# A change to a kernel

A Trainium2 kernel in raw Bass. Each change is traced through the code before it is run; then its result is given, and at the end why.

## The inputs

From the reference program:

~~~python
kernel_name = 'mk_hybrid_d1_jaxref_r8_26ca5f'
~~~

The reference program's inputs, by name, type and shape:

~~~text
L0_attn_a_x: float32 [16, 256, 128]
L0_attn_a_log_A_real: float32 [128, 64]
L0_attn_a_A_imag: float32 [128, 64]
L0_attn_a_C_re: float32 [128, 64]
L0_attn_a_C_im: float32 [128, 64]
L0_attn_a_log_dt: float32 [128]
L0_attn_a_D: float32 [128]
L0_attn_a_ln_w: float32 [128]
L0_attn_a_ln_b: float32 [128]
L0_attn_b_Wqkv: float32 [128, 384]
L0_attn_b_Wout: float32 [128, 128]
L0_ffn_gate_w: float32 [128, 8]
L0_ffn_gate_b: float32 [8]
L0_ffn_w1: float32 [8, 128, 512]
L0_ffn_b1: float32 [8, 512]
L0_ffn_w2: float32 [8, 512, 128]
L0_ffn_b2: float32 [8, 128]
L0_ffn_ws1: float32 [128, 512]
L0_ffn_bs1: float32 [512]
L0_ffn_ws2: float32 [512, 128]
L0_ffn_bs2: float32 [128]
~~~

## The kernel

This version passes the check below. Parts that the changes do not touch are left out, as marked.

~~~python
from contextlib import ExitStack
import numpy as np
import concourse.bass as bass
from concourse import mybir
ALU = mybir.AluOpType
ACT = mybir.ActivationFunctionType
AX = mybir.AxisListType
F32 = mybir.dt.float32
F16 = mybir.dt.float16
BF16 = mybir.dt.bfloat16
I32 = mybir.dt.int32
P = 128
D = 128
NB, SEQ = 16, 256
NT = NB * SEQ // P
TPB = SEQ // P
BANK = 512
EPS = 1e-5
NM = 64
LF = 16
NFFT = 2 * SEQ
NFT = NFFT // P
CB = BANK // D
NCG = NB // CB
ROUND = 12582912.0
TWO_PI_HI = 6.28125
TWO_PI_LO = 2 * np.pi - TWO_PI_HI
PI_IN = 3.1415925
NE, HID = 8, 512
NX = NE + 1
MT = HID // P
GT = BANK // P
NG = NT // GT
WS = 1024.0
UN = 8
SLOTS = 2 * NT + NE
ROW = 2 * D + 4
NH, HD = 16, 8
GH, HG = 4, 4
WQ = 64.0
LOGIT = WQ * WQ * HD ** 0.5
LOWEST = -3.0e38
ARENA = 22 * 1024 + 512
class Bag:
    pass
def norm_statistics(dve, link, stats, m):
    me, mo = stats[:, :, 1], stats[:, :, 4]
    se, so = stats[:, :, 2], stats[:, :, 5]
    dve.tensor_tensor(m.a, me, mo, ALU.add)
    dve.tensor_tensor(m.d, me, mo, ALU.subtract)
    link(dve.tensor_tensor(m.s, se, so, ALU.add))
    dve.tensor_scalar(m.mean, m.a, 0.5, None, ALU.mult)
    dve.tensor_tensor(m.q, m.d, m.d, ALU.mult)
    link(dve.tensor_scalar(m.s, m.s, 1.0 / D, EPS, ALU.mult, ALU.add))
    return dve.scalar_tensor_tensor(m.vareps, m.q, 0.25, m.s, ALU.mult, ALU.add)
def rows_of(buffer, first, last):
    m = Bag()
    m.a, m.d, m.s, m.q, m.mean, m.vareps, m.rstd, m.nmr = (buffer[:, i, first:last] for i in range(8))
    return m
def stage_semaphores(nc, ctx, prefix):
    taken = []
    def sem(name):
        taken.append(nc.alloc_semaphore(name=prefix + name))
        return taken[-1]
    def clear():
        nc.clear_and_free_semaphores(taken)
        nc.all_engine_barrier()
    ctx.callback(clear)
    return sem
def conv_stage(nc, t):
    with ExitStack() as ctx:
# ... lines 72 to 74 left out
        def carve(*shape):
            n = int(np.prod(shape))
            v = scratch[:, at[0]:at[0] + n]
            at[0] += n
            if len(shape) == 2:
                v = v.rearrange("p (a b) -> p a b", b=shape[1])
            if len(shape) == 3:
                v = v.rearrange("p (a b c) -> p a b c", b=shape[1], c=shape[2])
            return v
        FW = carve(TPB, NFFT)
        IV = carve(NFT, SEQ)
        PRM = carve(6, D)
        WLN = carve(2, D)
        OFF = carve(4)
        DCOL = carve(1)
        KEEP = carve(2)
        TMP = carve(24, D)
# ... lines 92 to 94 left out
        KCH = carve(SEQ)
        KLAG = carve(TPB, D)
        SPK = carve(4, 2, D)
        KDIG = PHR
        M4 = KQ.rearrange("p a h -> p (a h)").rearrange("p (k n) -> p k n", n=BANK)
        YS = scratch[:, mag_at:mag_at + 2 * NFT * BANK].rearrange("p (k n) -> p k n", n=BANK)
        RN = SINB.rearrange("p a h -> p (a h)").rearrange("p (k n) -> p k n", n=BANK)
        XN = t.XN
# ... lines 103 to 118 left out
        C_RE, C_IM, LAR, AIM, LDT, DT = 2, 3, 0, 1, 4, 5
        @block.sync
        def _(sp):
            sp.dma_start(PRM[:, 0:5, :], t.dram["params"].rearrange("k p h -> p k h")).then_inc(params_in, 16)
            sp.dma_start(OFF, t.dram["offsets"]).then_inc(params_in, 16)
            sp.dma_start(t.RES[:, 0:NT // 2, :], t.dram["x"].rearrange("b (t p) d -> p (b t) d", p=P)[:, 0:NT // 2, :]).then_inc(x_in, 16)
            sp.dma_start(FW, t.dram["fwd"].rearrange("t p f -> p t f")).then_inc(dct_in, 16)
            sp.dma_start(KEEP, t.dram["keep"]).then_inc(dct_in, 16)
            sp.wait_ge(empty_row, 2)
            for tag in "fg":
                sp.dma_start(t.dram["slots" + tag].rearrange("(s p) r -> p s r", p=P),
                             t.EMPTY.bitcast(I32).rearrange("p (o r) -> p o r", o=1).broadcast_to([P, SLOTS, ROW // 2])).then_inc(emptied, 16)
            sp.wait_ge(emptied, 32)
        @block.gpsimd
        def _(pool):
            def link(ins):
                link.n += 1
                ins.then_inc(pool_step, 1)
                pool.wait_ge(pool_step, link.n)
# ... lines 138 to 148 left out
            def sums(g, k):
                pool.wait_ge(prod_ready, 2 * g + k + 1)
                if g >= 2:
                    pool.wait_ge(inv_mm, 2 * (g - 1))
                ys = YS[:, NFT * (g % 2) + k, :]
                yi = YS[:, NFT * (g % 2) + 2 + k, :]
                nc.gpsimd.tensor_tensor(ys, M4[:, 0, :], M4[:, 1, :], ALU.subtract)
                nc.gpsimd.tensor_tensor(yi, M4[:, 2, :], M4[:, 3, :], ALU.add).then_inc(ys_ready, 1)
            def finish(g):
                s = slice(8 * g, 8 * g + 8)
                pool.wait_ge(r_var, g + 1)
                nc.gpsimd.tensor_tensor(m.rstd[:, s], m.vareps[:, s], t.MHALF[:, 0:8], ALU.pow).then_inc(r_rstd, 1)
                for tt in range(TPB):
                    pool.wait_ge(rn_ready, 2 * g + tt + 1)
                    rn = RN[:, 2 * (g % 2) + tt, :].rearrange("p (b h) -> p b h", h=D)
                    res = t.RES[:, 2 * CB * g + tt:2 * CB * (g + 1):2, :]
                    if g == 0 and tt == 0:
                        pool.wait_ge(ln_in, 48)
                    link(nc.gpsimd.tensor_tensor(rn, rn, WLN[:, 0:1, :].broadcast_to([P, CB, D]), ALU.mult))
# ... lines 168 to 176 left out
        def _(act):
# ... lines 178 to 208 left out
            for g in range(NCG):
                act.wait_ge(r_nmr, g + 1)
                for tt in range(TPB):
                    if g >= 2:
                        act.wait_ge(res_ready, 2 * (g - 2) + tt + 1)
# ... lines 214 to 220 left out
        def _(pe):
            def forward(g, k):
                n = 2 * g + k
                if n >= 2:
                    pe.wait_ge(prod_ready, n - 1)
                for i, ft in enumerate((k, 2 + k)):
                    for st in range(TPB):
                        ins = pe.matmul(ps[2 * (n % 2) + i], FW[:, st, P * ft:P * ft + P],
                                        XN[:, 2 * CB * g + st:2 * CB * (g + 1):2, :], start=(st == 0), stop=(st == TPB - 1))
                ins.then_inc(fwd_mm, 1)
            def inverse(g):
                pe.wait_ge(ys_ready, 2 * g + 2)
                for tt in range(TPB):
                    if g >= 1:
                        pe.wait_ge(rn_ready, 2 * (g - 1) + tt + 1)
                    for ft in range(NFT):
                        ins = pe.matmul(ps[6 + tt], IV[:, ft, P * tt:P * tt + P], YS[:, NFT * (g % 2) + ft, :],
                                        start=(ft == 0), stop=(ft == NFT - 1))
                    ins.then_inc(inv_mm, 1)
# ... lines 240 to 251 left out
            pe.wait_ge(kch_sb, 1)
            for i in range(TPB):
                ins = pe.transpose(ps[5][:, D * i:D * i + D], KCH[:, P * i:P * i + P], t.ID)
            ins.then_inc(klag_mm, 1)
            pe.wait_ge(klag_sb, 1)
            for ft in range(NFT):
                for st in range(TPB):
                    ins = pe.matmul(ps[4][:, D * ft:D * ft + D], FW[:, st, P * ft:P * ft + P], KLAG[:, st, :],
                                    start=(st == 0), stop=(st == TPB - 1))
            ins.then_inc(kf_mm, 1)
            pe.wait_ge(xn_ready, 1)
# ... lines 263 to 269 left out
        def _(dve):
            def link(ins):
                link.n += 1
                ins.then_inc(dve_step, 1)
                dve.wait_ge(dve_step, link.n)
            link.n = 0
            tt_, ts, stt = dve.tensor_tensor, dve.tensor_scalar, dve.scalar_tensor_tensor
            def turn_rest(phase, whole):
                link(ts(whole, phase, 1.0 / (2 * np.pi), ROUND, ALU.mult, ALU.add))
                link(ts(whole, whole, -ROUND, None, ALU.add))
                link(stt(phase, whole, -TWO_PI_HI, phase, ALU.mult, ALU.add))
                link(stt(phase, whole, -TWO_PI_LO, phase, ALU.mult, ALU.add))
                return ts(phase, phase, PI_IN, -PI_IN, ALU.min, ALU.max)
            EA, DTC = PRM[:, LAR, :], PRM[:, DT, :]
            AR, R1, R16, E1R, SN = (TMP[:, i, :] for i in (0, 1, 2, 3, 4))
            CS = TMP[:, 5, :]
# ... lines 286 to 305 left out
            CRE, CIM, AIMC = PRM[:, C_RE, :], PRM[:, C_IM, :], PRM[:, AIM, :]
            dve.wait_ge(mags, 1)
            dve.wait_ge(sines, 2)
            EXD = MAG2[:, 1, :]
# ... lines 310 to 352 left out
            FA, FB, FD = SPK[:, 0], SPK[:, 1], SPK[:, 2]
# ... lines 354 to 359 left out
            def wide(f):
                return f.rearrange("p (o h) -> p o h", o=1).broadcast_to([P, CB, D])
            def products(g, k):
                n = 2 * g + k
                dve.wait_ge(fwd_mm, n + 1)
                if n >= 1:
                    dve.wait_ge(ys_ready, n)
                re = ps[2 * (n % 2)].rearrange("p (b h) -> p b h", h=D)
                im = ps[2 * (n % 2) + 1].rearrange("p (b h) -> p b h", h=D)
                out = M4.rearrange("p k (b h) -> p k b h", h=D)
                tt_(out[:, 0], re, wide(FA[:, k, :]), ALU.mult)
                tt_(out[:, 1], im, wide(FB[:, k, :]), ALU.mult)
                tt_(out[:, 2], re, wide(FB[:, k, :]), ALU.mult)
                tt_(out[:, 3], im, wide(FD[:, k, :]), ALU.mult).then_inc(prod_ready, 1)
            def statistics(g):
                for tt in range(TPB):
                    dve.wait_ge(inv_mm, 2 * g + tt + 1)
                    for b in range(CB):
                        ins = dve.bn_stats(t.STATS[:, 4 * tt + b, :], ps[6 + tt][:, D * b:D * b + D])
                link(ins)
                mg = rows_of(t.NRM, NT + 8 * g, NT + 8 * g + 8)
                norm_statistics(dve, link, t.STATS[:, 0:8, :], mg).then_inc(r_var, 1)
                dve.wait_ge(r_rstd, g + 1)
                stt(mg.nmr, mg.mean, -1.0, mg.rstd, ALU.mult, ALU.mult).then_inc(r_nmr, 1)
# ... lines 384 to 389 left out
def weights_stage(nc, t):
    with ExitStack() as ctx:
        sem = stage_semaphores(nc, ctx, "w_")
        STG = t.arena[:, 0:4 * HID].rearrange("p (s n) -> p s n", n=HID)
# ... lines 394 to 403 left out
        BROW = t.arena[0:2, 4096:4096 + NE * HID]
# ... lines 405 to 407 left out
        def slot(i):
            v = STG[:, i % 4, 0:jobs[i][3]]
            return v.rearrange("p (m d) -> p m d", d=D) if len(jobs[i][1].shape) == 3 else v
        @block.sync
        def _(sp):
# ... lines 413 to 425 left out
        def _(pool):
            nc.gpsimd.memset(t.B1P, 0.0).then_inc(fixed, 1)
            nc.gpsimd.memset(t.ONES16, 1.0).then_inc(fixed, 1)
            nc.gpsimd.memset(t.BEFORE, 1.0).then_inc(fixed, 1)
            pool.wait_ge(fixed, 3)
            nc.gpsimd.affine_select(out=t.BEFORE, in_=t.BEFORE, compare_op=ALU.is_gt, fill=0.0, base=0,
                                    pattern=[[1, P]], channel_multiplier=-1).then_inc(fixed, 1)
        @block.scalar
        def _(act):
            nc.scalar.activation(t.ID16, t.ID, ACT.Copy)
            act.wait_ge(b1_in, 32)
            act.wait_ge(fixed, 1)
            nc.scalar.activation(BROW, BROW, ACT.Copy, scale=WS).then_inc(b1_scaled, 1)
            act.wait_ge(b1_scaled, 1)
            nc.scalar.activation(t.B1P[0:2], BROW.rearrange("p (e n) -> p e n", n=HID), ACT.Copy).then_inc(b1_high, 1)
            for i, job in enumerate(jobs):
                act.wait_ge(loaded[i % 4], 16 * (i // 4 + 1))
                nc.scalar.activation(job[1], slot(i), ACT.Copy, scale=job[4]).then_inc(high, 1)
        @block.vector
        def _(dve):
            dve.wait_ge(b1_high, 1)
            dve.scalar_tensor_tensor(t.B1P[0:2], t.B1P[0:2], t.LOW[0:2, 2:3], BROW.rearrange("p (e n) -> p e n", n=HID),
                                     ALU.mult, ALU.add).then_inc(b1_low, 1)
            for i, job in enumerate(jobs):
                dve.wait_ge(high, i + 1)
                dve.scalar_tensor_tensor(job[2], slot(i), job[4], job[1], ALU.mult, ALU.subtract).then_inc(low, 1)
# ... lines 452 to 459 left out
        def _(pool):
            pool.wait_ge(var, 1)
            nc.gpsimd.tensor_tensor(m.rstd, m.vareps, t.MHALF[:, 0:NT], ALU.pow).then_inc(rstd, 1)
        @block.tensor
        def _(pe):
            for g in range(NG):
                pe.wait_ge(xn, g + 1)
                if g >= 4:
                    pe.wait_ge(low, g - 3)
                for j in range(GT):
                    ins = pe.transpose(t.psum[g % 4][:, P * j:P * j + P], t.XN[:, GT * g + j, :], t.ID)
                ins.then_inc(turned, 1)
        @block.scalar
        def _(act):
            for g in range(NG):
                act.wait_ge(turned, g + 1)
                nc.scalar.activation(t.XTH[:, BANK * g:BANK * (g + 1)], t.psum[g % 4], ACT.Copy).then_inc(high, 1)
        @block.vector
        def _(dve):
            def link(ins):
                link.n += 1
                ins.then_inc(dve_step, 1)
                dve.wait_ge(dve_step, link.n)
# ... lines 483 to 497 left out
def route_stage(nc, t, tag):
    with ExitStack() as ctx:
# ... lines 500 to 506 left out
        CHOSEN = at[:, base:base + n // 2].bitcast(F16).rearrange("p (e t) -> p e t", t=NT)
        INC, POS, TEMP = (at[:, base + n * i:base + n * (i + 1)].rearrange("p (e t) -> p e t", t=NT) for i in range(1, 4))
        ONE = at[:, base + 4 * n:base + 5 * n]
        E8 = at[:, base + 5 * n:base + 5 * n + 8 * NE].rearrange("p (k e) -> p k e", e=NE)
        LASTS, COUNT, TILES, UPTO, SHIFT = (E8[:, i, :] for i in range(5))
        PK = at[:, base + 5 * n + 64:base + 5 * n + 64 + NT]
        CMP = at[0:1, base + 6 * n:base + 6 * n + SLOTS * NE].rearrange("p (s e) -> p s e", e=NE)
        EIDF = at[0:1, base + 6 * n + SLOTS * NE:base + 6 * n + SLOTS * (NE + 1)]
        ROWI, ROWF = t.ROWS.bitcast(I32), t.ROWS.bitcast(F32)
        L, EQ, V, O1, O2 = (at[:, i * n:(i + 1) * n].rearrange("p (t e) -> p t e", e=NE) for i in range(5))
        S = at[:, 5 * n:5 * n + 8 * NT].rearrange("p (k t) -> p k t", t=NT)
        M1, M2, MV, GAP, DEN = (S[:, i, :] for i in range(5))
        CT = at[0:NX, 2048:2048 + NT * P]
        block = ctx.enter_context(nc.Block())
        def wide(v):
            return v.rearrange("p (t o) -> p t o", o=1).broadcast_to([P, NT, NE])
# ... lines 523 to 547 left out
        def _(pool):
            nc.gpsimd.iota(ROWI[:, :, ROW // 2 - 2], pattern=[[P, NT]], base=0, channel_multiplier=1).then_inc(iotas, 1)
            pool.wait_ge(iotas, 1)
        @block.scalar
        def _(act):
            nc.scalar.activation(t.ROWS[:, :, 0:D], t.XN, ACT.Copy).then_inc(row_high, 1)
            act.wait_ge(gap, 1)
            nc.scalar.activation(GAP, GAP, ACT.Exp).then_inc(ratio, 1)
            for g in range(NG):
                act.wait_ge(turned, g + 1)
                nc.scalar.activation(CT[:, BANK * g:BANK * (g + 1)], t.psum[g % 2][0:NX, :], ACT.Copy).then_inc(combt, 1)
        @block.vector
        def _(dve):
            def link(ins):
                link.n += 1
                ins.then_inc(dve_step, 1)
                dve.wait_ge(dve_step, link.n)
# ... lines 565 to 567 left out
            def first_of_largest(out, logits, largest):
                link(dve.tensor_reduce(largest, logits, AX.X, ALU.max))
                link(tt(EQ, logits, wide(largest), ALU.is_equal))
                link(tt(V, EQ, rank, ALU.mult))
                link(dve.tensor_reduce(MV, V, AX.X, ALU.max))
                link(tt(out, V, wide(MV), ALU.is_equal))
# ... lines 574 to 629 left out
def shared_stage(nc, t, tag):
    with ExitStack() as ctx:
# ... lines 632 to 634 left out
        HF = t.arena[:, 0:2 * MT * BANK].rearrange("p (s m n) -> p s m n", m=MT, n=BANK)
        H16 = t.arena[:, 2 * MT * BANK:4 * MT * BANK].bitcast(F16).rearrange("p (s k m n) -> p s k m n", s=2, k=2, m=MT)
        e = NE
        BIAS = t.B1[:, e, :]
        ROWI, ROWF = t.ROWS.bitcast(I32), t.ROWS.bitcast(F32)
# ... lines 640 to 642 left out
        def _(pool):
            xs = t.dram["slots" + tag]
            for k in range(2):
                for i in range(NT):
                    nc.gpsimd.indirect_dma_start(xs, bass.IndirectOffsetOnAxis(ap=t.PLACE[:, k, i:i + 1], axis=0),
                                                 ROWI[:, i, :], None).then_inc(sent, 16)
                pool.wait_ge(sent, 16 * NT * (k + 1))
                if k == 0:
                    nc.gpsimd.iota(ROWI[:, :, ROW // 2 - 2], pattern=[[P, NT]], base=NT * P,
                                   channel_multiplier=1).then_inc(second, 1)
                    nc.gpsimd.tensor_copy(ROWF[:, :, ROW // 2 - 1], t.WEIGHT2).then_inc(second, 1)
                    pool.wait_ge(second, 2)
        @block.tensor
        def _(pe):
            def up(g):
                for m in range(MT):
                    pe.wait_ge(hidden, MT * g + m + 1)
                    ms, xs = slice(P * m, P * m + P), slice(BANK * g, BANK * (g + 1))
                    pe.matmul(t.psum[m], t.W1H[:, e, ms], t.XTH[:, xs], start=True, stop=False)
                    pe.matmul(t.psum[m], t.W1H[:, e, ms], t.XTL[:, xs], start=False, stop=False)
                    pe.matmul(t.psum[m], t.W1L[:, e, ms], t.XTH[:, xs], start=False, stop=True).then_inc(up_mm, 1)
            def down(g):
                pe.wait_ge(split, g + 3)
                pe.wait_ge(merged, g + 1)
                for j in range(GT):
                    out = t.psum[4 + g % 2][:, D * j:D * j + D]
                    for m in range(MT):
                        js = slice(P * j, P * j + P)
                        hh, hl = H16[:, g % 2, 0, m, js], H16[:, g % 2, 1, m, js]
                        pe.matmul(out, hh, t.W2H[:, e, m, :], start=(m == 0), stop=False)
                        pe.matmul(out, hh, t.W2L[:, e, m, :], start=False, stop=False)
                        ins = pe.matmul(out, hl, t.W2H[:, e, m, :], start=False, stop=(m == MT - 1))
                ins.then_inc(down_mm, 1)
# ... lines 676 to 681 left out
        def _(act):
            nc.scalar.activation(HF[0:1, 0, 0, 0:1], t.MHALF[0:1, 0:1], ACT.Gelu).then_inc(primed, 1)
            act.wait_ge(primed, 1)
            act.sem_inc(hidden, MT)
            for g in range(NG):
                act.wait_ge(split, g + 1)
                for m in range(MT):
                    act.wait_ge(up_mm, MT * g + m + 1)
                    nc.scalar.activation(HF[:, g % 2, m, :], t.psum[m], ACT.Gelu,
                                         bias=BIAS[:, m:m + 1], scale=1.0 / WS).then_inc(hidden, 1)
# ... lines 692 to 696 left out
            def split_step(g):
                s = g
                dve.wait_ge(down_mm, s + 1)
                dve.wait_ge(hidden, MT * s + 2 * MT)
                dve.tensor_copy(H16[:, g % 2, 0], HF[:, g % 2]).then_inc(high, 1)
                dve.wait_ge(high, s + 1)
                dve.tensor_tensor(H16[:, g % 2, 1], HF[:, g % 2], H16[:, g % 2, 0], ALU.subtract).then_inc(split, 1)
            def merge_step(g):
                dve.wait_ge(down_mm, g + 3)
                for j in range(GT):
                    res = t.RES[:, GT * g + j, :]
                    ins = dve.scalar_tensor_tensor(res, t.psum[4 + g % 2][:, D * j:D * j + D],
                                                   t.COMBE[:, e, GT * g + j:GT * g + j + 1], res, ALU.mult, ALU.add)
                ins.then_inc(merged, 1)
# ... lines 711 to 715 left out
def routed_stage(nc, t, tag):
    with ExitStack() as ctx:
        sem = stage_semaphores(nc, ctx, f"s{tag}_")
        at = [0]
        def carve(dt, *shape):
            n = int(np.prod(shape))
            words = n if dt == F32 else n // 2
            v = t.arena[:, at[0]:at[0] + words]
            at[0] += words
            v = v if dt == F32 else v.bitcast(dt)
            names = "abcde"[:len(shape)]
            if len(shape) > 1:
                v = v.rearrange(f"p ({' '.join(names)}) -> p {' '.join(names)}", **dict(zip(names, shape)))
            return v
        SLOT = [carve(F16, ROW) for _ in range(UN)]
        XST = [carve(F16, 2, P) for _ in range(2)]
        HF = [carve(F32, MT, P) for _ in range(2)]
        H16 = [carve(F16, 2, MT, P) for _ in range(4)]
        Y = [carve(F32, D) for _ in range(4)]
        BACK = [carve(F32, 2, NT // 4, D) for _ in range(2)]
# ... lines 736 to 742 left out
        def after(eng, s, n):
            if not (isinstance(n, int) and n <= 0):
                eng.wait_ge(s, n)
        def rounds(eng, body):
            body(0, True, False)
            with eng.Fori(1, SLOTS // UN - 1) as k:
                body(k, False, False)
            body(SLOTS // UN - 1, False, True)
        def written(k, i):
            return k * (16 * UN // 4) + 16 * (i // 4 + 1)
        @block.sync
        def _(sp):
            tiles = xs.rearrange("(s p) r -> s p r", p=P)
            def body(k, first, last):
                for i in range(UN):
                    after(sp, y_out[i % 4], written(k, i) - 16 * (UN // 4))
                    sp.dma_start(SLOT[i].bitcast(I32), tiles[k * UN + i]).then_inc(slot_in[i], 16)
# ... lines 760 to 769 left out
        def _(pool):
            def body(k, first, last):
                for i in range(UN):
                    after(pool, gated, k * UN + i)
                    after(pool, y_set, k * UN + i + 1)
                    nc.gpsimd.tensor_tensor(t.GATE[:, 0:1], t.MHALF[:, 0:1], t.MHALF[:, 0:1], ALU.add).then_inc(gated, 1)
                    target = SLOT[i].bitcast(I32)[:, ROW // 2 - 2:ROW // 2 - 1]
                    nc.gpsimd.indirect_dma_start(yo, bass.IndirectOffsetOnAxis(ap=target, axis=0), Y[i % 4], None,
                                                 bounds_check=2 * NT * P - 1, oob_is_err=False).then_inc(y_out[i % 4], 16)
            rounds(pool, body)
        @block.tensor
        def _(pe):
            def turn(k, i):
                n = k * UN + i
                after(pe, slot_in[i], 16 * k + 16)
                after(pe, xt_set, n - 1)
                for part in range(2):
                    ins = pe.transpose(ps[i % 2].bitcast(F16)[:, P * part:P * part + P],
                                       SLOT[i][:, P * part:P * part + P], t.ID16)
                ins.then_inc(turned, 1)
            def up(k, i, e):
                n = k * UN + i
                after(pe, xt_set, n + 1)
                after(pe, hidden, n - 1)
                bank = ps[2 + i % 2]
                for m in range(MT):
                    out, ms = bank[:, P * m:P * m + P], slice(P * m, P * m + P)
                    pe.matmul(out, t.B1P[:, e, ms], t.ONES16, start=True, stop=False)
                    pe.matmul(out, t.W1H[:, e, ms], XST[i % 2][:, 0], start=False, stop=False)
                    pe.matmul(out, t.W1H[:, e, ms], XST[i % 2][:, 1], start=False, stop=False)
                    ins = pe.matmul(out, t.W1L[:, e, ms], XST[i % 2][:, 0], start=False, stop=True)
                ins.then_inc(up_mm, 1)
            def down(k, i, e):
                n = k * UN + i
                after(pe, split, n + 1)
                after(pe, y_set, n - 1)
                out = ps[4 + i % 2][:, 0:D]
                for m in range(MT):
                    hh, hl = H16[i % 4][:, 0, m], H16[i % 4][:, 1, m]
                    pe.matmul(out, hh, t.W2H[:, e, m, :], start=(m == 0), stop=False)
                    pe.matmul(out, hh, t.W2L[:, e, m, :], start=False, stop=False)
                    ins = pe.matmul(out, hl, t.W2H[:, e, m, :], start=False, stop=(m == MT - 1))
                ins.then_inc(down_mm, 1)
            def expert_values(k, table):
                regs = [pe.alloc_register(f"{tag}{table}{i}_{counter()}") for i in range(UN)]
                pe.load(regs, t.EID[0:1, table, k, :])
                return [pe.snap(r, min_val=0, max_val=NE - 1) for r in regs]
            names = [0]
            def counter():
                names[0] += 1
                return names[0]
            def body(k, first, last):
                mine = expert_values(k, 0)
                late = expert_values(k, 1)
                if first:
                    turn(0, 0)
                for i in range(UN):
                    if not (last and i == UN - 1):
                        turn(k if i < UN - 1 else k + 1, (i + 1) % UN)
                    up(k, i, mine[i])
                    if not (first and i < 2):
                        down(k, i - 2, late[i])
                if last:
# ... lines 833 to 836 left out
        def _(act):
            def take(k, i):
                n = k * UN + i
                after(act, turned, n + 1)
                after(act, up_mm, n - 1)
                nc.scalar.activation(XST[i % 2], ps[i % 2].bitcast(F16)[:, 0:2 * P].rearrange("p (k n) -> p k n", n=P),
                                     ACT.Copy).then_inc(xt_set, 1)
            def body(k, first, last):
                if first:
                    take(0, 0)
                for i in range(UN):
                    n = k * UN + i
                    if not (last and i == UN - 1):
                        take(k if i < UN - 1 else k + 1, (i + 1) % UN)
                    after(act, up_mm, n + 1)
                    after(act, split, n - 1)
                    nc.scalar.activation(HF[i % 2], ps[2 + i % 2].rearrange("p (m n) -> p m n", n=P), ACT.Gelu,
                                         scale=1.0 / WS).then_inc(hidden, 1)
# ... lines 855 to 857 left out
        def _(dve):
            def weigh(k, i):
                n = k * UN + i
                after(dve, down_mm, n + 1)
                after(dve, y_out[i % 4], written(k, i) - 16)
                j = i % UN
                dve.tensor_scalar(Y[i % 4], ps[4 + i % 2][:, 0:D], SLOT[j].bitcast(F32)[:, ROW // 2 - 1:ROW // 2],
                                  None, ALU.mult).then_inc(y_set, 1)
            def body(k, first, last):
                for i in range(UN):
                    n = k * UN + i
# ... lines 869 to 872 left out
                    dve.tensor_tensor(H16[i % 4][:, 1], HF[i % 2], H16[i % 4][:, 0], ALU.subtract).then_inc(split, 1)
                    if not (first and i < 2):
                        weigh(k, i - 2)
                if last:
# ... lines 877 to 886 left out
def attention_stage(nc, t):
    with ExitStack() as ctx:
        sem = stage_semaphores(nc, ctx, "a_")
        at = [0]
        def carve(dt, *shape):
            n = int(np.prod(shape))
            words = n if dt == F32 else n // 2
            v = t.arena[:, at[0]:at[0] + words]
            at[0] += words
            v = v if dt == F32 else v.bitcast(dt)
            names = "abcde"[:len(shape)]
            if len(shape) > 1:
                v = v.rearrange(f"p ({' '.join(names)}) -> p {' '.join(names)}", **dict(zip(names, shape)))
            return v
        QPAD = [carve(F16, HG, GH, SEQ) for _ in range(2)]
        KST = [carve(F16, HG, SEQ) for _ in range(2)]
        QST = carve(F16, HG, SEQ)
        HI = carve(F16, 2, SEQ)
        V32 = [carve(F32, TPB, NH, 32) for _ in range(2)]
        PR = [carve(F32, 3, BANK) for _ in range(2)]
        OT = [carve(F32, HG, SEQ) for _ in range(2)]
        ATT = carve(F32, TPB, D)
        ATH, ATL = carve(F16, SEQ), carve(F16, SEQ)
        MX = carve(F32, 2, TPB, GH, 2)
        M16 = carve(F16, 2, TPB, GH, 2, 2)
        MROW = [carve(F16, SEQ) for _ in range(2)]
        RC = carve(F32, TPB, NH)
        IDB, MASKB, MASKT = carve(BF16, P), carve(BF16, GH, P), carve(BF16, GH, P)
        ID16 = t.ID16
        CWF, CRF = carve(F32, 2 * HG, P), carve(F32, SEQ)
        CW, CR = carve(F16, 2 * HG, P), carve(F16, SEQ)
        LOWROW = t.LOW
        XH = t.XTH.rearrange("p (b n) -> p b n", n=SEQ)
        XL = t.XTL.rearrange("p (b n) -> p b n", n=SEQ)
        RESB = t.RES.rearrange("p (b t) d -> p b (t d)", t=TPB)
# ... lines 922 to 925 left out
            "proj", "v_mm", "hi", "parts", "vset", "m_mm", "m_red", "m16", "mt_mm", "mrow_set"))
        qpad_in, mrow_in = [sem(f"qpad_in{h}") for h in range(2)], [sem(f"mrow_in{h}") for h in range(2)]
        (st_mm, exps, av_mm, ot_set, ft_mm, att, fa_mm, att_hi, att_lo, fo_mm, added) = (sem(n) for n in (
            "st_mm", "exps", "av_mm", "ot_set", "ft_mm", "att", "fa_mm", "att_hi", "att_lo", "fo_mm", "added"))
        block = ctx.enter_context(nc.Block())
        def after(eng, s, n):
            if not (isinstance(n, int) and n <= 0):
                eng.wait_ge(s, n)
        def steps(body):
            def peeled(b):
                body(b, b % 2, (0 <= b < NB, -1 <= b < NB - 1, b < NB - 2, 1 <= b))
            return peeled, lambda b, q: body(b, q, (True, True, True, True))
        def pipeline(eng, body):
            peeled, full = steps(body)
            for b in range(-2, 2):
                peeled(b)
            with eng.Fori(0, (NB - 4) // 2) as k:
                for i in range(2):
                    full(2 * k + (2 + i), i)
            for b in range(NB - 2, NB + 1):
                peeled(b)
        @block.sync
        def _(sp):
            sp.dma_start(CWF[0:3], t.dram["cw"]).then_inc(consts_in, 16)
            sp.dma_start(CRF[0:3], t.dram["cr"]).then_inc(consts_in, 16)
            sp.wait_ge(ready, 1)
            def spread_q(c, r, h):
                after(sp, parts, 8 * c + 4 * h + 4)
                for g in range(GH):
                    q = slice(32 * g, 32 * g + 32)
                    sp.dma_start(QPAD[r][q, 2 * h:2 * h + 2, g, :], QST[q, 2 * h:2 * h + 2, :]).then_inc(qpad_in[h], 16)
            def spread_m(c, r, h):
                after(sp, mrow_set, 2 * c + h + 1)
                for g in range(GH):
                    for part in range(2):
                        row, src = 32 * g + 26 + part, 4 * g + 2 * part
                        sp.dma_start(QPAD[r][row:row + 1, 2 * h:2 * h + 2, g, :],
                                     MROW[h][src:src + 2, :]).then_inc(mrow_in[h], 16)
            def body(b, q, stages):
                second, first, projections, output = stages
                if second:
                    spread_m(b, q, 1)
                if projections:
                    spread_q(b + 2, q, 0)
                if first:
                    spread_m(b + 1, 1 - q, 0)
                if projections:
                    spread_q(b + 2, q, 1)
            pipeline(sp, body)
        @block.gpsimd
        def _(pool):
            for v in (QPAD[0], QPAD[1], V32[0], V32[1], IDB, MASKB, MASKT):
                nc.gpsimd.memset(v, 0.0).then_inc(cleared, 1)
            pool.wait_ge(cleared, 7)
            for v in V32:
                nc.gpsimd.memset(v[:, :, :, 8:9], 1.0).then_inc(masks, 1)
            nc.gpsimd.affine_select(out=IDB, in_=IDB, compare_op=ALU.not_equal, fill=1.0, base=0,
                                    pattern=[[-1, P]], channel_multiplier=1).then_inc(masks, 1)
            nc.gpsimd.affine_select(out=MASKB, in_=MASKB, compare_op=ALU.is_ge, fill=-1.0e30, base=0,
                                    pattern=[[0, GH], [-1, P]], channel_multiplier=1).then_inc(masks, 1)
            nc.gpsimd.affine_select(out=MASKT, in_=MASKT, compare_op=ALU.is_ge, fill=-1.0e30, base=0,
                                    pattern=[[0, GH], [1, P]], channel_multiplier=-1).then_inc(masks, 1)
        @block.tensor
        def _(pe):
            def project(c, G):
                for k in range(2):
                    out = ps[0][:, SEQ * k:SEQ * k + SEQ]
                    for i, (w, x) in enumerate(((t.QKWH, XH), (t.QKWH, XL), (t.QKWL, XH))):
                        pe.matmul(out, w[:, HG * k + G, :], x[:, c, :], start=(i == 0), stop=False)
                    ins = pe.matmul(out, CW[0:3, HG * k + G, :], CR[0:3, :], start=False, stop=True)
                ins.then_inc(proj, 1)
            def values(c):
                for tile in range(TPB):
                    js = slice(P * tile, P * tile + P)
                    for i, (x, w) in enumerate(((XH, t.VOWH), (XL, t.VOWH), (XH, t.VOWL))):
                        ins = pe.matmul(ps[0][:, js], x[:, c, js], w[:, 0:D], start=(i == 0), stop=(i == 2))
                ins.then_inc(v_mm, 1)
            def maxima(c, r, G):
                if G % 2 == 0:
                    after(pe, qpad_in[G // 2], 64 * c + 64)
                for k in range(3):
                    n = 3 * G + k
                    bank = ps[2 + n % 2]
                    after(pe, m_red, 12 * c + n - 1)
                    if k == 0:
                        pe.matmul(bank, IDB, MASKB.rearrange("p g n -> p (g n)"), start=True, stop=False)
                        for g in range(GH):
                            ins = pe.matmul(bank[:, P * g:P * g + P], QPAD[r][:, G, g, 0:P], KST[r][:, G, 0:P],
                                            start=False, stop=(g == GH - 1))
                    else:
                        out = bank.rearrange("p (h t n) -> p h t n", t=TPB, n=P)
                        pe.matmul(out[:, :, 1, :], IDB, MASKB[:, 0:2, :], start=True, stop=False, skip_group_check=True)
                        for h in range(2):
                            g = 2 * (k - 1) + h
                            for tile in range(TPB):
                                ins = pe.matmul(out[:, h, tile, :], QPAD[r][:, G, g, P:2 * P],
                                                KST[r][:, G, P * tile:P * tile + P], start=False,
                                                stop=(h == 1 and tile == 1), skip_group_check=True)
                    ins.then_inc(m_mm, 1)
            def turn_maxima(c, h):
                after(pe, m16, 2 * c + h + 1)
                for tile in range(TPB):
                    ins = pe.transpose(ps[0].bitcast(F16)[0:16, P * tile:P * tile + P],
                                       M16[:, h, tile].rearrange("p g c h -> p (g c h)"), ID16)
                ins.then_inc(mt_mm, 1)
            def scores(b, q, G):
                if G % 2 == 0:
                    after(pe, mrow_in[G // 2], 128 * b + 128)
                after(pe, exps, 4 * b + G)
                for a in range(2):
                    out = ps[5 + a].rearrange("p (h t n) -> p h t n", t=TPB, n=P)
                    pe.matmul(out[:, :, 0, :], IDB, MASKT[:, 0:2, :], start=True, stop=False, skip_group_check=True)
                    pe.matmul(ps[5 + a], KST[q][:, G, 0:P], QPAD[q][:, G, 2 * a:2 * a + 2, :], start=False, stop=True,
                              skip_group_check=True)
                pe.matmul(ps[7], IDB, MASKT.rearrange("p g n -> p (g n)"), start=True, stop=False)
                pe.matmul(ps[7], KST[q][:, G, P:2 * P], QPAD[q][:, G, :, P:2 * P], start=False, stop=True).then_inc(st_mm, 1)
            def weigh(b, q, G):
                after(pe, exps, 4 * b + G + 1)
                if G == 0:
                    after(pe, vset, b + 1)
                if G % 2 == 0:
                    after(pe, ot_set, 2 * b - 1 + G // 2)
                half = ps[4][:, SEQ * (G % 2):SEQ * (G % 2) + SEQ]
                for g in range(GH):
                    out = half[32 * g:32 * g + 32, :]
                    early = PR[G % 2][:, g // 2, SEQ * (g % 2):SEQ * (g % 2) + SEQ]
                    late = PR[G % 2][:, 2, P * g:P * g + P]
                    pe.matmul(out, V32[q][:, 0, 4 * G + g, :], early, start=True, stop=False)
                    ins = pe.matmul(out[:, P:2 * P], V32[q][:, 1, 4 * G + g, :], late, start=False, stop=True)
                ins.then_inc(av_mm, 1)
            def turn_back(b, q, tile):
                if tile == 0:
                    after(pe, ot_set, 2 * b + 2)
                    after(pe, added, b)
                else:
                    after(pe, att, 2 * b + 1)
                for G in range(HG):
                    ins = pe.transpose(ps[1][:, P * G:P * G + P], OT[q][:, G, P * tile:P * tile + P], t.ID)
                ins.then_inc(ft_mm, 1)
            def turn_out(b):
                after(pe, att, 2 * b + 2)
                for tile in range(TPB):
                    ins = pe.transpose(ps[1][:, P * tile:P * tile + P], ATT[:, tile, :], t.ID)
                ins.then_inc(fa_mm, 1)
            def project_out(b):
                after(pe, att_lo, b + 1)
                for tile in range(TPB):
                    js, out = slice(P * tile, P * tile + P), slice(SEQ + P * tile, SEQ + P * tile + P)
                    for i, (x, w) in enumerate(((ATH, t.VOWH), (ATL, t.VOWH), (ATH, t.VOWL))):
                        ins = pe.matmul(ps[1][:, out], x[:, js], w[:, D:2 * D], start=(i == 0), stop=(i == 2))
                ins.then_inc(fo_mm, 1)
            def body(b, q, stages):
                second, first, projections, output = stages
                for G in range(HG):
                    if second:
                        scores(b, q, G)
                    if first:
                        maxima(b + 1, 1 - q, G)
                    if output:
                        if G < TPB:
                            turn_back(b - 1, 1 - q, G)
                        elif G == 2:
                            turn_out(b - 1)
                        else:
                            project_out(b - 1)
                    if G == 0 and second:
                        after(pe, vset, b + 1)
                        turn_maxima(b, 1)
                    if G == 2 and first:
                        if projections:
                            after(pe, parts, 8 * b + 20)
                        turn_maxima(b + 1, 0)
                    if projections:
                        if G % 2 == 0:
                            after(pe, mrow_set, 2 * b + 2 + G // 2)
                        after(pe, parts, 8 * b + 16 + 2 * G)
                        project(b + 2, G)
                    if second:
                        weigh(b, q, G)
                    if first and G == HG - 1:
                        if projections:
                            after(pe, parts, 8 * b + 24)
                        after(pe, mrow_set, 2 * b + 3)
                        values(b + 1)
            pe.wait_ge(cast, 2)
            pe.wait_ge(masks, 5)
            pipeline(pe, body)
        @block.scalar
        def _(act):
            act.wait_ge(consts_in, 32)
            nc.scalar.activation(CW[0:3], CWF[0:3], ACT.Copy).then_inc(cast, 1)
            nc.scalar.activation(CR[0:3], CRF[0:3], ACT.Copy).then_inc(cast, 1)
            nc.scalar.activation(RC[0:1, 0, 0:1], t.MHALF[0:1, 0:1], ACT.Exp).then_inc(cast, 1)
            act.wait_ge(cast, 3)
            act.wait_ge(masks, 2)
            act.sem_inc(ready, 1)
            def highs(c, G):
                after(act, proj, 4 * c + G + 1)
                nc.scalar.activation(HI, ps[0].rearrange("p (k n) -> p k n", n=SEQ), ACT.Copy).then_inc(hi, 1)
            def values(c, r):
                after(act, v_mm, c + 1)
                nc.scalar.activation(V32[r][:, :, :, 0:8], ps[0][:, 0:SEQ].rearrange("p (t h d) -> p t h d", t=TPB, d=8),
                                     ACT.Copy).then_inc(vset, 1)
            def maxima_rows(c, h):
                after(act, mt_mm, 2 * c + h + 1)
                after(act, mrow_in[h], 128 * c)
                nc.scalar.activation(MROW[h][0:16, :], ps[0].bitcast(F16)[0:16, 0:SEQ], ACT.Copy).then_inc(mrow_set, 1)
            def expo(b, G):
                after(act, st_mm, 4 * b + G + 1)
                after(act, av_mm, 4 * b + G - 1)
                nc.scalar.activation(PR[G % 2], t.psum_all[:, 5:8, :], ACT.Exp, scale=1.0 / LOGIT).then_inc(exps, 1)
            def take_out(b, q, half):
                after(act, av_mm, 4 * b + 2 * half + 2)
                nc.scalar.activation(OT[q][:, 2 * half:2 * half + 2, :], ps[4].rearrange("p (g n) -> p g n", n=SEQ),
                                     ACT.Copy).then_inc(ot_set, 1)
            def out_high(b):
                after(act, fa_mm, b + 1)
                nc.scalar.activation(ATH, ps[1][:, 0:SEQ], ACT.Copy).then_inc(att_hi, 1)
            def body(b, q, stages):
                second, first, projections, output = stages
                for G in range(HG):
                    if second:
                        expo(b, G)
                    if output and G == 2:
                        out_high(b - 1)
                    if G == 0 and second:
                        maxima_rows(b, 1)
                    if G == 2 and first:
                        maxima_rows(b + 1, 0)
                    if projections:
                        highs(b + 2, G)
                    if second and G % 2 == 1:
                        take_out(b, q, G // 2)
                if first:
                    values(b + 1, 1 - q)
            pipeline(act, body)
        @block.vector
        def _(dve):
            tt, ts, stt = dve.tensor_tensor, dve.tensor_scalar, dve.scalar_tensor_tensor
            def split(c, r, G):
                after(dve, hi, 4 * c + G + 1)
                if G % 2 == 0:
                    after(dve, qpad_in[G // 2], 64 * c)
                after(dve, st_mm, 4 * c + G - 7)
                for k, out in enumerate((QST, KST[r])):
                    stt(out[:, G, :], HI[:, k, :], LOWROW[:, k:k + 1], ps[0][:, SEQ * k:SEQ * k + SEQ],
                        ALU.mult, ALU.add).then_inc(parts, 1)
            def reduce(c, G):
                for k in range(3):
                    n = 3 * G + k
                    after(dve, m_mm, 12 * c + n + 1)
                    if k == 0:
                        out, src = MX[:, G // 2, 0, :, G % 2], ps[2 + n % 2].rearrange("p (g n) -> p g n", n=P)
                    else:
                        out, src = MX[:, G // 2, 1, 2 * (k - 1):2 * k, G % 2], ps[2 + n % 2].rearrange("p (g n) -> p g n", n=SEQ)
                    dve.tensor_reduce(out, src, AX.X, ALU.max).then_inc(m_red, 1)
            def split_maxima(c, h):
                after(dve, m_red, 12 * c + 6 * h + 6)
                after(dve, mt_mm, 2 * c + h - 1)
                mx = MX[:, h].rearrange("p t g h -> p (t g) h")
                hi_m, lo_m = (M16[:, h, :, :, i, :].rearrange("p t g h -> p (t g) h") for i in range(2))
                ts(hi_m, mx, -1.0 / 1024, None, ALU.mult).then_inc(m_high, 1)
                after(dve, m_high, 2 * c + h + 1)
                stt(lo_m, mx, -1.0 / 1024, hi_m, ALU.mult, ALU.subtract).then_inc(m16, 1)
            def normalise(b, tile):
                after(dve, ft_mm, 2 * b + tile + 1)
                src = ps[1].rearrange("p (h d) -> p h d", d=32)
                dve.reciprocal(RC[:, tile, :], src[:, :, 8]).then_inc(rc_set, 1)
                dve.wait_ge(rc_set, 2 * b + tile + 1)
                tt(ATT[:, tile, :].rearrange("p (h d) -> p h d", d=8), src[:, :, 0:8],
                   RC[:, tile, :].rearrange("p (h o) -> p h o", o=1).broadcast_to([P, NH, 8]), ALU.mult).then_inc(att, 1)
            def out_low(b):
                after(dve, att_hi, b + 1)
                tt(ATL, ps[1][:, 0:SEQ], ATH, ALU.subtract).then_inc(att_lo, 1)
            def add(b):
                after(dve, fo_mm, b + 1)
                stt(RESB[:, b, :], ps[1][:, SEQ:2 * SEQ], 1.0 / (WQ * WQ), RESB[:, b, :], ALU.mult, ALU.add).then_inc(added, 1)
            def body(b, q, stages):
                second, first, projections, output = stages
                for G in range(HG):
                    if first:
                        reduce(b + 1, G)
                        if G % 2 == 1:
                            split_maxima(b + 1, G // 2)
                    if output:
                        if G < TPB:
                            normalise(b - 1, G)
                        elif G == 2:
                            out_low(b - 1)
                        else:
                            add(b - 1)
                    if projections:
                        split(b + 2, q, G)
            pipeline(dve, body)
def host_tables():
    c = {}
    s = np.arange(SEQ)
    f = np.arange(SEQ)
    ang = 2 * np.pi * np.outer(s, f) / NFFT
    fwd = np.concatenate([np.cos(ang), -np.sin(ang)], 1)
    fwd[:, SEQ] = (-1.0) ** s
    inv = np.concatenate([2 * np.cos(ang.T), -2 * np.sin(ang.T)], 0) / NFFT
    inv[0] = 1.0 / NFFT
    inv[SEQ] = (-1.0) ** s / NFFT
    c["fwd"] = fwd.reshape(TPB, P, NFFT)
    c["inv"] = inv.reshape(NFT, P, SEQ)
    off = np.zeros((P, 4))
    off[:NM] = [np.pi / 2, np.pi / 2, np.pi, 0]
    off[NM:] = [np.pi, 0, np.pi / 2, 0]
# ... lines 1235 to 1239 left out
    c["rank"] = np.tile(np.arange(NE, 0, -1.0), (P, 1))
# ... lines 1241 to 1258 left out
def build(nc, dram):
    with ExitStack() as ctx:
        t = Bag()
        t.dram = dram
        def sb(name, shape, dt=F32):
            return ctx.enter_context(nc.sbuf_tensor(name, shape, dt))
# ... lines 1265 to 1270 left out
        t.psum_all = ctx.enter_context(nc.psum_tensor("banks", [P, 8, BANK], F32))[:]
# ... lines 1272 to 1305 left out
def write_out(nc, t):
    with nc.semaphore("stored") as stored, nc.Block() as block:
        @block.sync
        def _(sp):
            sp.dma_start(t.dram["out"].rearrange("b (t p) d -> p (b t) d", p=P), t.RES).then_inc(stored, 16)
            sp.wait_ge(stored, 16)
def kernel(**inputs):
    import concourse.bacc as bacc
    from concourse.bass_utils import run_bass_kernel_spmd
    def of(name):
        return np.asarray(inputs["L0_" + name])
    def both(a):
        return np.concatenate([a.T, a.T], 0)
# ... lines 1319 to 1338 left out
    dram = {k: nc.dram_tensor("in_" + k, v.shape, F32, kind="ExternalInput").ap() for k, v in arrays.items()}
    for tag in "fg":
        dram["slots" + tag] = nc.dram_tensor("slots_" + tag, (SLOTS * P, ROW // 2), I32).ap()
        dram["expert_out" + tag] = nc.dram_tensor("expert_out_" + tag, (2 * NT * P, D), F32).ap()
    dram["out"] = nc.dram_tensor("out_x", (NB, SEQ, D), F32, kind="ExternalOutput").ap()
# ... lines 1344 to 1347 left out
~~~

## The check

Each version is built for the chip and then run in the instruction-level simulator with its race detector on. The run must end, and the outputs must be finite and agree with the reference within bounds. A version can fail by a data race, a semaphore race, a deadlock, NaN or inf, wrong values, a read of memory that it has not written, or a refusal by the build. The simulator fills memory that was never written with NaN and refuses most reads of bytes that still belong to an earlier tile. The race detector takes semaphore waits and drains, with what follows from them, as order. Queue order serves between TensorE's matmuls and transposes, except in the row-tile case below; on another engine it does not order a compute instruction's write after an earlier compute instruction's read, whatever the distance. It also counts as data races, when nothing orders them, two engines on one PSUM bank and 32-partition quadrant, reads included; two matmuls from different row tiles of one tiling mode into one bank and quadrant; and two Pool instructions in which different Q7 cores both read or both write the same 16 partitions, the cores being counted from each operand's start partition. A wait on an engine's compute instruction covers its earlier compute instructions. Most reads of SBUF or PSUM bytes last written under another tensor's name are refused, padding included.

## Change 1, to the kernel above

~~~diff
--- before.py
+++ after.py
@@ -1000,10 +1000,10 @@
                     for i, (x, w) in enumerate(((XH, t.VOWH), (XL, t.VOWH), (XH, t.VOWL))):
                         ins = pe.matmul(ps[0][:, js], x[:, c, js], w[:, 0:D], start=(i == 0), stop=(i == 2))
                 ins.then_inc(v_mm, 1)
-            def maxima(c, r, G):
-                if G % 2 == 0:
+            def maxima(c, r, G, blocks):
+                if G % 2 == 0 and 0 in blocks:
                     after(pe, qpad_in[G // 2], 64 * c + 64)
-                for k in range(3):
+                for k in blocks:
                     n = 3 * G + k
                     bank = ps[2 + n % 2]
                     after(pe, m_red, 12 * c + n - 1)
@@ -1080,14 +1080,7 @@
                     if second:
                         scores(b, q, G)
                     if first:
-                        maxima(b + 1, 1 - q, G)
-                    if output:
-                        if G < TPB:
-                            turn_back(b - 1, 1 - q, G)
-                        elif G == 2:
-                            turn_out(b - 1)
-                        else:
-                            project_out(b - 1)
+                        maxima(b + 1, 1 - q, G, (0, 1))
                     if G == 0 and second:
                         after(pe, vset, b + 1)
                         turn_maxima(b, 1)
@@ -1100,6 +1093,15 @@
                             after(pe, mrow_set, 2 * b + 2 + G // 2)
                         after(pe, parts, 8 * b + 16 + 2 * G)
                         project(b + 2, G)
+                    if first:
+                        maxima(b + 1, 1 - q, G, (2,))
+                    if output:
+                        if G < TPB:
+                            turn_back(b - 1, 1 - q, G)
+                        elif G == 2:
+                            turn_out(b - 1)
+                        else:
+                            project_out(b - 1)
                     if second:
                         weigh(b, q, G)
                     if first and G == HG - 1:
@@ -1146,14 +1148,14 @@
                 for G in range(HG):
                     if second:
                         expo(b, G)
-                    if output and G == 2:
-                        out_high(b - 1)
                     if G == 0 and second:
                         maxima_rows(b, 1)
                     if G == 2 and first:
                         maxima_rows(b + 1, 0)
                     if projections:
                         highs(b + 2, G)
+                    if output and G == 2:
+                        out_high(b - 1)
                     if second and G % 2 == 1:
                         take_out(b, q, G // 2)
                 if first:
~~~

### Trace

1. The hunks, in order:
   - `maxima` gains `blocks`. It touches banks `ps[2]`/`ps[3]`, `m_red`, `m_mm` and the `qpad_in` wait.
   - The PE body calls blocks `(0, 1)` after `scores`. The output branch (`ps[1]`: `ft_mm`, `fa_mm`, `fo_mm`) leaves that place.
   - Block `(2,)` and the output branch now follow `project(b + 2, G)` (`ps[0]`, `proj`) and precede `weigh`.
   - ACT's `out_high` (reads `ps[1]`, writes `ATH`, `att_hi`) moves behind `maxima_rows` and `highs`.

2. Block numbering. For each G the tuples issue k = 0, 1, 2, so n runs 3G, 3G+1, 3G+2 and `m_mm` still counts 12c+n+1. At c=0, G=1: n=3 waits `m_red` 2, n=4 waits 3, n=5 waits 4, so each bank's previous block has been reduced. Block 2 has no `qpad_in` wait, but block 0 of the same G took it earlier on the same PE queue. No block's accumulation group is open while `project` runs, and `project` uses another bank, so no `has_written` bits are disturbed.

3. Could block 2 hang now that it sits behind `project`? DVE runs `reduce(b+1,G)` before `split(b+2,G)`, so `split` G needs block 2 of G. `project(b+2,G)` waits `parts, 8 * b + 16 + 2 * G`, which is `split` of G-1. At b=1, G=1 the value is 26, met by `split(3,0)`; that needs block 2 and `turn_back` of G=0, both already issued. At G=0 the value is 24, met by `split(2,3)` of the preceding body. No cycle.

4. G=2, where ACT and PE meet. PE issues `turn_maxima(b+1,0)`, then `project`, which waits `mrow_set` 2b+3. ACT supplies that from `maxima_rows(b+1,0)`. Does anything before it on ACT need the later `turn_out`? ACT now runs `expo(b,2)`, `maxima_rows`, `highs`, `out_high`. `highs` needs `proj`, already issued. `out_high` waits `fa_mm`, which PE issues after block 2; that block needs only `m_red` through n=6. `turn_out` needs `att` 2b from `normalise(b-1,1)` at G=1. With `out_high` in its former place the two queues would have locked; the move avoids that.

5. DVE at G=2: `reduce`, `out_low(b-1)` (`att_hi`), `split`. At G=3 PE's `project` waits `parts` 8b+22, and `project_out` waits `att_lo` b; both come from that G=2 pass. DVE's `add(b-1)` needs `fo_mm`, issued before `values`, which waits `split(b+2,3)`. ACT's `take_out(b,1)` waits for `weigh(b,3)`, while `weigh` needs only `expo(b,3)`. All advance.

6. Edges of the loop:
   - b=-2: only projections.
   - b=-1: blocks 0 and 1, `project(1,0)` with `mrow_set` 0 skipped and `parts` 8, then block 2.
   - b=14: no `project`. `turn_maxima(15,0)` could overwrite `ps[0]` before `maxima_rows(14,1)` has read it, but `scores(14,2)` waits `mrow_in[1]` 128·14+128, which follows that read.
   - b=15: `expo`, then `out_high`, as `turn_out` follows `scores`.
   - b=16: output only.

7. `ps[1]` and its buffers. `turn_back` tile 0 waits `added`, tile 1 waits `att`, `turn_out` waits the next `att`, and `project_out` waits `att_lo`, which follows `att_hi`. These waits moved with their functions. `ATH` is rewritten only after `fa_mm`, and that `turn_out` lies behind the previous `project_out` on PE, whose matmuls complete in program order per the Trainium skill's TensorE page.

8. `ps[4]`: `weigh(b,2)` waits `ot_set` only to 2b, where `take_out(b,0)` makes 2b+1. Is the bank still being read? `weigh` also waits `exps` 4b+3, and ACT issues `expo(b,2)` after `take_out(b,0)`, so that wait covers the read. At G=0, `exps` 4b+1 likewise covers `take_out(b-1,1)`.

9. QPAD: `spread_m(b+1,1-q,0)` writes the half for G=0,1 once `mrow_set` 2b+3 arrives. `turn_maxima(b+1,0)` at G=2 comes after every block of G=0,1; the delayed block 2 of G=2 reads the other half. `spread_m(b+1,·,1)` waits for the next body. `split(b+2)` writes `KST[q]`, while `maxima(b+1)` reads `KST[1-q]`.

10. No operand or shape is new, and both `maxima` calls pass `blocks`. The riskiest change is `project` at G=2 ahead of `turn_out`; ACT's moved `out_high` closes it. No fault was met, so the forecast is a pass.

Verdict before the run: it passes the check (chance of passing: 95 in 100).

### Result

The version passed the check.

## Why change 1 passed

A near version deadlocked:

~~~text
DeadlockException: Deadlock detected!
simulate(): machine quiescent with 8 timeline(s) still parked — deadlock:
  Core 0: PE waits for ACT, ACT waits for PE.
  The program has branches, so an instruction said to be still to come may never run.
  Core 0: PE is stuck at I-6911 (EventSemaphore, just before kernel.py:994): a_mrow_set (Sem116) is 4 and must be >= 5. ACT I-8007 (Activation, kernel.py:1134) would add 1, but comes 2 instructions after I-8004, where ACT is stuck; 7 more instructions would add to it.
[cut]
~~~

From that version to this one:

~~~diff
--- before.py
+++ after.py
@@ -1149,6 +1149,4 @@
                     if second:
                         expo(b, G)
-                    if output and G == 2:
-                        out_high(b - 1)
                     if G == 0 and second:
                         maxima_rows(b, 1)
@@ -1157,4 +1155,6 @@
                     if projections:
                         highs(b + 2, G)
+                    if output and G == 2:
+                        out_high(b - 1)
                     if second and G % 2 == 1:
                         take_out(b, q, G // 2)
~~~

The place most easily broken is the step G = 2, where the output branch has moved behind `project(b + 2, G)` on PE.

There `project` is preceded by `after(pe, mrow_set, 2 * b + 2 + G // 2)`, that is 2b+3. That count is raised by ACT's `maxima_rows(b + 1, 0)`. `turn_out(b - 1)`, which raises `fa_mm`, now comes after `project`. ACT's `out_high(b - 1)` waits for `fa_mm` to reach b, so it must not stand before `maxima_rows` on ACT's in-order queue. The change puts it after `highs(b + 2, G)`, whose `proj` PE issues before `turn_out`.

The near version kept `out_high` directly behind `expo`. At b = 1, the first body with output, PE needs `mrow_set` 5, while `maxima_rows` for (0,0), (0,1), (1,0) and (1,1) have given 4. The message prints exactly this: 4, must be >= 5. ACT's I-8007, which would add 1, stands behind I-8004, likely the wait on `fa_mm` for `out_high(0)`; the message does not print that semaphore. `turn_out(0)` stands behind PE's stuck wait. In the original order `turn_out` preceded `project`, which protected the early `out_high`.

The rule comes from the code: a queue stops at an unmet wait, so the two queues must supply each other in matching order. The simulator pass settles nothing about the chip (not run).

The trace in hindsight. The forecast was right. Step 4 decided it: it named the `fa_mm`/`mrow_set` lock that the former place of `out_high` would cause, and the near version's message bears it out. One clause of step 2 is false for odd G: there block 0 takes no `qpad_in` wait, because of `G % 2 == 0`, and the wait taken by block 0 of G-1 covers both; the conclusion stands. The recount agrees: `parts` 26 at b = 1, G = 1; `parts` 8b+22 at G = 3; `m_red` 2, 3, 4 for n = 3, 4, 5; `ot_set` 2b+1 after `take_out(b,0)`. The pass settles steps 5 and 6 on the loop's ends and step 8 on `ps[4]` as far as the simulator goes.

To carry over. When work on one queue is moved behind a wait that another engine feeds, check that engine's queue for an earlier wait on the moved work, at the first trip where both branches are active (here b = 1, G = 2).
